# Folding the linear bias through the down projection on Pool instead of four thin matmuls, with a reordering of the diffusion stage on ScalarE and VectorE

A Trainium2 kernel in raw Bass, reviewed for correctness before it was run.

## The reference

~~~python
import numpy as np
import jax
import jax.numpy as jnp
def _softmax(x, axis=-1):
    return jax.nn.softmax(x, axis=axis)
def _gelu(x):
    return jax.nn.gelu(x, approximate=True)
def _silu(x):
    return jax.nn.silu(x)
def _sigmoid(x):
    return jax.nn.sigmoid(x)
def _layernorm(x, axis=-1, eps=1e-05):
    m = jnp.mean(x, axis=axis, keepdims=True)
    v = jnp.var(x, axis=axis, keepdims=True)
    return (x - m) / jnp.sqrt(v + eps)
def _scatter_add(tgt, idx, src, axis=0):
    return tgt.at[idx].add(src)
def _segment_sum(src, seg, n):
    return jax.ops.segment_sum(src, seg, n)
kernel_name = 'mk_cond_resid_d4_seqx_r2_d25dea'
def setup_inputs(seed: int=0):
    np.random.seed(seed)
    _w = jnp.asarray
    def _rec_inputs():
        import jax
        import jax.numpy as jnp
        _rk = jax.random.key(seed)
        x = 0.5 + 0.2887 * jax.random.normal(jax.random.fold_in(_rk, 1), (8, 1024, 512), jnp.float32)
        _lenS = 1024 - jax.random.randint(jax.random.fold_in(_rk, 7), (8,), 0, max(1, 1024 // 4) + 1, jnp.int32)
        _lenS2 = 1024 - jax.random.randint(jax.random.fold_in(_rk, 8), (8,), 0, max(1, 1024 // 4) + 1, jnp.int32)
        condB_zX = jax.random.uniform(jax.random.fold_in(_rk, 11), (8,), jnp.float32, 0.0, 0.983423)
        condB_zY = jax.random.uniform(jax.random.fold_in(_rk, 12), (8,), jnp.float32, 0.0, 0.979075)
        condB_zR = jax.random.uniform(jax.random.fold_in(_rk, 13), (8,), jnp.float32, 0.0, 0.9968)
        itok_B_0_2 = jax.random.randint(jax.random.fold_in(_rk, 14), (8,), 0, 3, jnp.int32)
        itok_B_0_7 = jax.random.randint(jax.random.fold_in(_rk, 15), (8,), 0, 8, jnp.int32)
        itok_B_0_6 = jax.random.randint(jax.random.fold_in(_rk, 16), (8,), 0, 7, jnp.int32)
        return (x, condB_zX, condB_zY, condB_zR, itok_B_0_2, itok_B_0_7, itok_B_0_6)
    x, condB_zX, condB_zY, condB_zR, itok_B_0_2, itok_B_0_7, itok_B_0_6 = _rec_inputs()
    def _L0_cond_setup():
        import jax, jax.numpy as jnp
        import numpy as np
        key = jax.random.key(seed)
        k1, k2, k3, k4 = jax.random.split(key, 4)
        B, H, W = (64, 512, 512)
        return {'y': jax.random.uniform(k1, (B, H, W), dtype=jnp.float32), 'zX': jax.random.uniform(k2, (B, 1), dtype=jnp.float32), 'zY': jax.random.uniform(k3, (B, 1), dtype=jnp.float32), 'zR': jax.random.uniform(k4, (B, 1), dtype=jnp.float32), 'dx': 1, 'dy': 1}
    _L0_cond_all = _L0_cond_setup()
    _L0_cond_in = {k: v for k, v in _L0_cond_all.items() if k in ()}
    del _L0_cond_all
    def _L1_cond_setup():
        import jax, jax.numpy as jnp
        import numpy as np
        NEG_INF = -1e+30
        key = jax.random.key(seed)
        k1, k2, k3, k4, k5 = jax.random.split(key, 5)
        B, S, D, A = (16, 512, 512, 128)
        hidden = jax.random.normal(k1, (B, S, D), dtype=jnp.float32)
        W1 = jax.random.normal(k2, (D, A), dtype=jnp.float32) / np.sqrt(D)
        b1 = jax.random.normal(k3, (A,), dtype=jnp.float32) * 0.01
        v = jax.random.normal(k4, (A,), dtype=jnp.float32) / np.sqrt(A)
        prompt_type_ids = jax.random.randint(k5, (B,), 0, 3, dtype=jnp.int32)
        return {'hidden': hidden, 'W1': W1, 'b1': b1, 'v': v, 'prompt_type_ids': prompt_type_ids}
    _L1_cond_all = _L1_cond_setup()
    _L1_cond_in = {k: v for k, v in _L1_cond_all.items() if k in ('W1', 'b1', 'v')}
    del _L1_cond_all
    def _L2_cond_setup():
        import jax, jax.numpy as jnp
        import numpy as np
        S, O, H = (8, 512, 512)
        B, N = (32, 256)
        key = jax.random.key(seed)
        k1, k2, k3, k4 = jax.random.split(key, 4)
        x = jax.random.normal(k1, (B, N, H), dtype=jnp.float32)
        subject_id = jax.random.randint(k2, (B,), 0, S)
        wbound = jnp.sqrt(2.0 / 6.0) * jnp.sqrt(3.0 / H)
        weight = jax.random.uniform(k3, (S, O, H), minval=-wbound, maxval=wbound, dtype=jnp.float32)
        bbound = 1.0 / jnp.sqrt(H)
        bias = jax.random.uniform(k4, (S, O), minval=-bbound, maxval=bbound, dtype=jnp.float32)
        return {'x': x, 'subject_id': subject_id, 'weight': weight, 'bias': bias}
    _L2_cond_all = _L2_cond_setup()
    _L2_cond_in = {k: v for k, v in _L2_cond_all.items() if k in ('weight', 'bias')}
    del _L2_cond_all
    def _L3_cond_setup():
        import jax, jax.numpy as jnp
        import numpy as np
        N_PROFILES = 8
        HIDDEN = 512
        BOTTLENECK = 128
        EPS = 1e-05
        key = jax.random.key(seed)
        ks = jax.random.split(key, 8)
        B, S, H, K, P = (16, 1024, HIDDEN, BOTTLENECK, N_PROFILES)
        down_w = jax.random.normal(ks[0], (P, H, K), dtype=jnp.float32) * (1.0 / np.sqrt(H))
        down_b = jax.random.normal(ks[1], (P, K), dtype=jnp.float32) * 0.01
        up_w = jax.random.normal(ks[2], (P, K, H), dtype=jnp.float32) * (1.0 / np.sqrt(K))
        up_b = jax.random.normal(ks[3], (P, H), dtype=jnp.float32) * 0.01
        ln_g = jnp.ones((P, H), dtype=jnp.float32)
        ln_b = jnp.zeros((P, H), dtype=jnp.float32)
        hidden = jax.random.normal(ks[4], (B, S, H), dtype=jnp.float32)
        profile_ids = jax.random.randint(ks[5], (B,), 0, P)
        return {'hidden': hidden, 'profile_ids': profile_ids, 'down_w': down_w, 'down_b': down_b, 'up_w': up_w, 'up_b': up_b, 'ln_g': ln_g, 'ln_b': ln_b}
    _L3_cond_all = _L3_cond_setup()
    _L3_cond_in = {k: v for k, v in _L3_cond_all.items() if k in ('down_w', 'down_b', 'up_w', 'up_b', 'ln_g', 'ln_b')}
    del _L3_cond_all
    return {'x': x, 'condB_zX': condB_zX, 'condB_zY': condB_zY, 'condB_zR': condB_zR, 'itok_B_0_2': itok_B_0_2, 'itok_B_0_7': itok_B_0_7, 'itok_B_0_6': itok_B_0_6, 'L1_cond_W1': _L1_cond_in['W1'], 'L1_cond_b1': _L1_cond_in['b1'], 'L1_cond_v': _L1_cond_in['v'], 'L2_cond_weight': _L2_cond_in['weight'], 'L2_cond_bias': _L2_cond_in['bias'], 'L3_cond_down_w': _L3_cond_in['down_w'], 'L3_cond_down_b': _L3_cond_in['down_b'], 'L3_cond_up_w': _L3_cond_in['up_w'], 'L3_cond_up_b': _L3_cond_in['up_b'], 'L3_cond_ln_g': _L3_cond_in['ln_g'], 'L3_cond_ln_b': _L3_cond_in['ln_b']}
def reference(x, condB_zX, condB_zY, condB_zR, itok_B_0_2, itok_B_0_7, itok_B_0_6, L1_cond_W1, L1_cond_b1, L1_cond_v, L2_cond_weight, L2_cond_bias, L3_cond_down_w, L3_cond_down_b, L3_cond_up_w, L3_cond_up_b, L3_cond_ln_g, L3_cond_ln_b):
    import jax
    import jax.numpy as jnp
    def _L0_cond_ref(y, zX, zY, zR, dx, dy):
        import jax, jax.numpy as jnp
        import numpy as np
        yp_x = jnp.pad(y, ((0, 0), (0, 0), (1, 1)), mode='reflect')
        lap_x = (yp_x[:, :, :-2] - 2.0 * y + yp_x[:, :, 2:]) / (dx * dx)
        yp_y = jnp.pad(y, ((0, 0), (1, 1), (0, 0)), mode='reflect')
        lap_y = (yp_y[:, :-2, :] - 2.0 * y + yp_y[:, 2:, :]) / (dy * dy)
        du_dt = zX[:, :, None] * lap_x + zY[:, :, None] * lap_y + zR[:, :, None] * y * (1.0 - y)
        return du_dt
    def _L1_cond_ref(hidden, W1, b1, v, prompt_type_ids):
        import jax, jax.numpy as jnp
        import numpy as np
        NEG_INF = -1e+30
        B, S, D = hidden.shape
        attn_in = jnp.tanh(jnp.einsum('bsd,da->bsa', hidden, W1) + b1)
        scores = jnp.einsum('bsa,a->bs', attn_in, v)
        idx = jnp.arange(S)
        j = idx[:, None]
        l = idx[None, :]
        prefix_m = l <= j
        postfix_m = l >= j
        cloze_m = l != j
        pt = prompt_type_ids[:, None, None]
        mask = jnp.where(pt == 0, prefix_m[None], jnp.where(pt == 1, postfix_m[None], cloze_m[None]))
        masked_scores = jnp.where(mask, scores[:, None, :], NEG_INF)
        p = jax.nn.softmax(masked_scores, axis=-1)
        cnt = jnp.sum(mask, axis=-1).astype(hidden.dtype)
        pooled = jnp.einsum('bjl,bld->bjd', p, hidden) / cnt[..., None]
        return pooled
    def _L2_cond_ref(x, subject_id, weight, bias):
        import jax, jax.numpy as jnp
        import numpy as np
        S, O, H = (8, 512, 512)
        B, N = (32, 256)
        W = weight[subject_id]
        b = bias[subject_id]
        y = jnp.einsum('bnh,boh->bno', x, W) + b[:, None, :]
        return y
    def _L3_cond_ref(hidden, profile_ids, down_w, down_b, up_w, up_b, ln_g, ln_b):
        import jax, jax.numpy as jnp
        import numpy as np
        N_PROFILES = 8
        HIDDEN = 512
        BOTTLENECK = 128
        EPS = 1e-05
        Wd = down_w[profile_ids]
        bd = down_b[profile_ids][:, None]
        Wu = up_w[profile_ids]
        bu = up_b[profile_ids][:, None]
        g = ln_g[profile_ids][:, None]
        b = ln_b[profile_ids][:, None]
        z = jax.nn.relu(jnp.einsum('bsh,bhk->bsk', hidden, Wd) + bd)
        y = hidden + jnp.einsum('bsk,bkh->bsh', z, Wu) + bu
        mu = jnp.mean(y, axis=-1, keepdims=True)
        var = jnp.mean(jnp.square(y - mu), axis=-1, keepdims=True)
        return (y - mu) * jax.lax.rsqrt(var + EPS) * g + b
    x = x + _L0_cond_ref(x, condB_zX[:, None], condB_zY[:, None], condB_zR[:, None], 1, 1)
    x = x + _L1_cond_ref(x, L1_cond_W1, L1_cond_b1, L1_cond_v, itok_B_0_2)
    x = x + _L2_cond_ref(x, itok_B_0_7, L2_cond_weight, L2_cond_bias)
    x = x + _L3_cond_ref(x, itok_B_0_6, L3_cond_down_w, L3_cond_down_b, L3_cond_up_w, L3_cond_up_b, L3_cond_ln_g, L3_cond_ln_b)
    return x
_drawn_inputs = setup_inputs
def setup_inputs(seed=0):
    import zlib
    import numpy as np
    out = dict(_drawn_inputs(seed))
    spreads = {'L3_cond_ln_g': (1.0, 0.2), 'L3_cond_ln_b': (0.0, 0.1)}
    factors = {'L1_cond_W1': 8.0,
     'L1_cond_b1': 8.0,
     'L1_cond_v': 8.0,
     'L3_cond_down_b': 8.0,
     'L3_cond_up_b': 7.821}
    for name, (base, spread) in spreads.items():
        noise = np.random.default_rng([zlib.crc32(name.encode()), seed]).standard_normal(out[name].shape)
        drawn = base * np.exp(spread * noise) if base else spread * noise
        out[name] = jnp.asarray(drawn.astype(out[name].dtype))
    for name, factor in factors.items():
        out[name] = (out[name] * factor).astype(out[name].dtype)
    return out
~~~

## The kernel before

This version passed the check below.

Parts that the change does not touch are left out, as marked.

~~~python
from contextlib import ExitStack
import numpy as np
import concourse.bass as bass
from concourse import mybir
F32 = mybir.dt.float32
F32R = mybir.dt.float32r
I32 = mybir.dt.int32
ALU = mybir.AluOpType
ACT = mybir.ActivationFunctionType
AX = mybir.AxisListType
P = 128
BIG = -1.0e30
EPS = 1e-5
TABLE = 7
Z_X, Z_Y, CENTRE, MINUS_R, IS_PREFIX, IS_POSTFIX, IS_CLOZE = range(7)
def wait_past(eng, sem, count):
    if isinstance(count, int) and count <= 0:
        return
    eng.wait_ge(sem, count)
class Chain:
    def __init__(self, sem, per_batch):
        self.sem, self.per_batch, self.n = sem, per_batch, 0
# ... lines 23 to 30 left out
def build(nc, x, condB_zX, condB_zY, condB_zR, itok_B_0_2, itok_B_0_7, itok_B_0_6,
          L1_W1, L1_b1, L1_v, L2_w, L2_b, L3_dw, L3_db, L3_uw, L3_ub, L3_g, L3_b, out):
    B, S, D = x.shape
    A = L1_W1.shape[1]
    NJ = S // P
    KD = D // P
    NC = NJ // 2
    NSUB, NPROF = L2_w.shape[0], L3_dw.shape[0]
    assert A == P and NJ == 8 and KD == 4
    HALF = S // 2
    NB = NJ * NJ
    MASK = P + NB + NJ
    YB, XB, OB = 3, 2, 4
    with ExitStack() as ctx:
        def sb(name, shape, dt=F32):
            return ctx.enter_context(nc.sbuf_tensor(name, shape, dt))
        def ps(name, cols):
            return ctx.enter_context(nc.psum_tensor(name, [P, cols], F32))
        def sem(name):
            return ctx.enter_context(nc.semaphore(name))
        ident = sb("ident", [P, P])
        masks = sb("masks", [P, 3, MASK])
        ones = sb("ones", [P, P])
        v_col = sb("v_col", [P, 1])
        b1_col = sb("b1_col", [P, 1])
# ... lines 56 to 71 left out
        prod = sb("prod", [P, 2, NJ, NJ])
        x2f = sb("x2f", [P, 2, S])
        x1, x1t, x2h, x2l = [], [], [], []
        for q in range(2):
            with nc.sbuf_tensor(f"x1t{q}", [P, KD, S], F32) as a:
                x1t.append(a)
            x2l.append(sb(f"x2l{q}", [P, KD, S], F32R))
            with nc.sbuf_tensor(f"x1{q}", [P, KD, NJ, P], F32) as a:
                x1.append(a)
            x2h.append(sb(f"x2h{q}", [P, KD, S], F32R))
        wn = sb("wn", [P, KD, D])
        wth = sb("wth", [P, KD, D], F32R)
        wtl = sb("wtl", [P, KD, D], F32R)
        wd = sb("wd", [P, KD, P])
        vh = sb("vh", [P, KD, P], F32R)
        vl = sb("vl", [P, KD, P], F32R)
        wu = sb("wu", [P, D])
        wuh = sb("wuh", [P, 2, D], F32R)
        wul = sb("wul", [P, 2, D], F32R)
        b_col = sb("b_col", [P, KD])
        bd_col = sb("bd_col", [P, 1])
        bz = sb("bz", [P, 1])
        up_bias = sb("up_bias", [P, D])
        ln_bias = sb("ln_bias", [P, D])
        g_row = sb("g_row", [P, 2, D])
        bias_all = sb("bias_all", [P, 2, D])
        delta = sb("delta", [P, D])
        zf = x2f[:, 0, :]
        zh = sb("zh", [P, S], F32R)
        zl = sb("zl", [P, S], F32R)
        x3 = sb("x3", [P, XB, D])
        o_sb = sb("o_sb", [P, OB, D])
        strip = o_sb[:, 0, 0:P + 2]
        beside = o_sb[:, 0, 2 * P:3 * P]
        ends = o_sb[0:2 * NJ, 1:3, :].rearrange("p i (j m) -> p (i j) m", m=P)
        edges = o_sb[0:2 * NJ, 3, :]
        own0 = x2f[:, :, :].rearrange("p i (j d) -> p i j d", j=2)
        stats = sb("stats", [P, OB, 6])
        mv = sb("mv", [P, OB, 2])
        norm = sb("norm", [P, 2 * OB + 2])
        ve, rstd = norm[:, 0:OB], norm[:, OB:2 * OB]
        minus_half, carrier = norm[:, 2 * OB:2 * OB + 1], norm[:, 2 * OB + 1:2 * OB + 2]
        ys = [ps(f"y{i}", D) for i in range(YB)]
        NF = 5
        front_ps = ctx.enter_context(nc.psum_tensor("front_ps", [P, NF, 512], F32))
        pair_a = front_ps[:, 0:2, :].rearrange("p b n -> p (b n)")
        pair_b = front_ps[:, 2:4, :].rearrange("p b n -> p (b n)")
        cbank = front_ps[:, 4, :]
        HIDDEN = (slice(0, HALF), slice(HALF, HALF + 2 * P), slice(HALF + 2 * P, S))
        hidden_ps = (cbank, cbank[:, 0:2 * P], pair_a[:, 0:2 * P])
        row_ps = [ys[0][:, :], ys[1][:, :], ys[2][:, :], cbank, ys[0][:, :], ys[1][:, :], ys[2][:, :], ys[0][:, :]]
        W_PARTS = ((0, 1), (2,), (3,))
        w_ps = (pair_b, cbank, cbank)
        SN, ZG = cbank[:, 0:NJ], cbank[:, NJ:2 * NJ]
        BZ = pair_a[:, 512:513]
        GROUPS = ((0, 3), (3, 6), (6, 8))
        GROUP_BANK = ((0, 1, 2), (3, 4, 2))
        GROUP_ORDER = (2, 0, 1)
        NG = len(GROUPS)
# ... lines 131 to 134 left out
        MI = cols(NJ)
        MDIAG, MCAR, M, NEGM = cols(NJ), cols(NJ), cols(NJ), cols(NJ)
        KM = cols(NB)
        ARG = cols(2 * NJ + NB)
        EX = cols(2 * NJ + NB)
        E_ROW, KAP, ALH = EX[:, 0:NJ], EX[:, NJ:NJ + NB], EX[:, NJ + NB:]
        ZD, CC, ZT, RZ, AL = cols(NJ), cols((KD + 1) * NJ), cols(NJ), cols(NJ), cols(NJ)
# ... lines 142 to 152 left out
        cur_ready = sem("cur_ready")
        wt_loaded = sem("wt_loaded")
        row_loaded = sem("row_loaded")
        up_loaded = sem("up_loaded")
# ... lines 157 to 174 left out
        g_ps = sem("g_ps")
        cc_ready = sem("cc_ready")
        al_ready = sem("al_ready")
        pn_ready = sem("pn_ready")
        al_ps = sem("al_ps")
        pt_ps = sem("pt_ps")
        alb_ready = sem("alb_ready")
        pt_ready = sem("pt_ready")
        p_mm = sem("p_mm")
        x2s = sem("x2s")
        x2h_ready = sem("x2h_ready")
        x2l_ready = sem("x2l_ready")
        x2l_last = sem("x2l_last")
        wn_ready = sem("wn_ready")
        v_ps = sem("v_ps")
        vh_ready = sem("vh_ready")
        vl_ready = sem("vl_ready")
        bz_ps = sem("bz_ps")
        bz_ready = sem("bz_ready")
        wt_ps = sem("wt_ps")
        wth_ready = sem("wth_ready")
        wtl_ready = sem("wtl_ready")
        wuh_ready = sem("wuh_ready")
        wul_ready = sem("wul_ready")
        bias_ready = sem("bias_ready")
        g_loaded = sem("g_loaded")
        z_ps = sem("z_ps")
        zf_ready = sem("zf_ready")
        zl_ready = sem("zl_ready")
        y_ps = sem("y_ps")
        delta_ready = sem("delta_ready")
        shifted = sem("shifted")
        y_seeded = sem("y_seeded")
        x3_ready = sem("x3_ready")
        u_ps = sem("u_ps")
        y_free = sem("y_free")
        last_sum = sem("last_sum")
# ... lines 212 to 225 left out
        CREDIT = NJ
        LAST, FIRST_LAST = B - 1, 2
        CONST_DMAS, SCALAR_DMAS, CONST_MADE = 3, 4, 3
        X_DMAS = [5] + [2] * (NC - 1)
        BELOW_DMAS = [1] * (NC - 1) + [4]
# ... lines 231 to 245 left out
        def _(sp):
            def col(a):
                return a.rearrange("(p o) -> p o", o=1)
            def spread(a):
                return a.rearrange("(o b) -> o b", o=1).to_broadcast([P, B])
            def load_scalars():
                for q, z in enumerate((condB_zX, condB_zY, condB_zR)):
# ... lines 253 to 288 left out
            def load_rows(n):
# ... lines 290 to 294 left out
                for dst, row in ((bias_all[:, n % 2, :], L2_b[bass.ds(subject, 1), :]),
                                 (up_bias[:, :], L3_ub[bass.ds(profile, 1), :]),
                                 (ln_bias[:, :], L3_b[bass.ds(profile, 1), :])):
                    sp.dma_start(dst, row.to_broadcast([P, D])).then_inc(row_loaded, 16)
            def load_up(n):
                profile = token(itok_B_0_6, n, NPROF)
# ... lines 301 to 303 left out
            def load_linear(n):
                subject = token(itok_B_0_7, n, NSUB)
                profile = token(itok_B_0_6, n, NPROF)
                wait_past(sp, wt_ps, 3 * n)
                wait_past(sp, bz_ps, n)
                sp.dma_start(wn[:, :, :], L2_w[bass.ds(subject, 1), :, :].rearrange(
                    "s (k p) h -> p (s k) h", p=P)).then_inc(wt_loaded, 16)
                sp.dma_start(wd[:, :, :], L3_dw[bass.ds(profile, 1), :, :].rearrange(
                    "s (k p) h -> p (s k) h", p=P)).then_inc(wt_loaded, 16)
                sp.dma_start(b_col[:, :], L2_b[bass.ds(subject, 1), :].rearrange(
                    "s (k p) -> p (s k)", p=P), allow_slow_non_contiguous=True).then_inc(wt_loaded, 16)
                wait_past(sp, bz_ready, n)
                sp.dma_start(bd_col[:, :], L3_db[bass.ds(profile, 1), :].rearrange("s p -> p s")
                             ).then_inc(wt_loaded, 16)
            def load_scale(n, q):
                profile = token(itok_B_0_6, n, NPROF)
# ... lines 320 to 351 left out
        def _(pool):
            own = [0]
            def link(ins):
                own[0] += 1
                ins.then_inc(pool_own, 1)
                pool.wait_ge(pool_own, own[0])
            def diagonals():
# ... lines 359 to 367 left out
                pool.wait_ge(ends_made, 1)
                link(pool.memset(ident[:, :], 0.0))
                pool.affine_select(out=ident[:, :], in_=ident[:, :], compare_op=ALU.not_equal, fill=1.0,
                                   base=0, pattern=[[-1, P]], channel_multiplier=1).then_inc(const_made, 1)
            def constants():
                link(pool.memset(masks[:, :, :], 0.0))
                for kind, (op, sign) in enumerate(((ALU.is_ge, 1), (ALU.is_ge, -1), (ALU.not_equal, 1))):
                    own_block = masks[:, kind, 0:P]
                    link(pool.affine_select(out=own_block, in_=own_block, compare_op=op, fill=BIG,
                                            base=0, pattern=[[-sign, P]], channel_multiplier=sign))
                for kind, (op, sign) in enumerate(((ALU.is_gt, 1), (ALU.is_gt, -1), (ALU.not_equal, 1))):
                    pairs = masks[:, kind, P:P + NB].rearrange("p (a b) -> p a b", b=NJ)
                    link(pool.affine_select(out=pairs, in_=pairs, compare_op=op, fill=BIG, base=0,
                                            pattern=[[sign, NJ], [-sign, NJ]], channel_multiplier=0))
                count = [masks[:, kind, P + NB:MASK] for kind in range(3)]
                link(pool.iota(iota_i[:, :], pattern=[[P, NJ]], base=1, channel_multiplier=1))
                link(pool.tensor_copy(count[0], iota_i[:, :]))
                link(pool.tensor_scalar(count[1], count[0], -1.0, float(S + 1), ALU.mult, ALU.add))
                link(pool.memset(count[2], float(S - 1)))
                link(pool.tensor_tensor(masks[:, 0, :], masks[:, 0, :], masks[:, 2, :], ALU.subtract))
                pool.tensor_tensor(masks[:, 1, :], masks[:, 1, :], masks[:, 2, :],
                                   ALU.subtract).then_inc(const_made, 1)
                link(pool.memset(ones[:, :], 1.0))
                pool.memset(minus_half[:, :], -0.5).then_inc(const_made, 1)
            def add_below(m, c):
# ... lines 393 to 409 left out
                pool.wait_ge(halo, NC * m + c + 1)
                wait_past(pool, l0_done, NC * m + c - 1)
                pool.tensor_tensor(xd[:, c % 2, :, :], xn[:, c, :, 0:D], xn[:, c, :, 2:D + 2],
                                   ALU.add).then_inc(pool_a, 1)
            def first_left_and_right(c):
                pool.wait_ge(halo, c + 1)
                wait_past(pool, scaled_rows, c - 1)
                pool.tensor_tensor(xd[:, c % 2, :, :], xn[:, c, :, 0:D], xn[:, c, :, 2:D + 2],
                                   ALU.add).then_inc(pool_a, 1)
            def add_biases(n):
                pool.wait_ge(row_loaded, 48 * n + 48)
                both = bias_all[:, n % 2, :]
                pool.tensor_tensor(both, both, up_bias[:, :], ALU.add).then_inc(bias_ready, 1)
            def make_delta(n):
                pool.wait_ge(row_loaded, 48 * n + 48)
                wait_past(pool, scaled, NJ * n)
                pool.tensor_tensor(delta[:, :], ln_bias[:, :], up_bias[:, :],
                                   ALU.subtract).then_inc(delta_ready, 1)
            def root(b, t):
                r = t % OB
                pool.wait_ge(ve_ready, NJ * b + t + 1)
                pool.tensor_tensor(rstd[:, r:r + 1], ve[:, r:r + 1], minus_half[:, :],
                                   ALU.pow).then_inc(rstd_ready, 1)
            def finish(b, t):
                pool.wait_ge(scaled, NJ * b + t + 1)
                pool.wait_ge(base_stored[t % XB], 16 * (NJ // XB * b + t // XB) + 32)
                pool.dma_start(out[bass.ds(b, 1), blk(t), :].rearrange("b p d -> p (b d)"),
                               o_sb[:, t % OB, :], accum_op=ALU.add).then_inc(stored[t % OB], 16)
            def left_and_right_behind(m, c):
                pool.wait_ge(around, NC * (m - 1) + c)
                left_and_right(m, c)
            def rest_up(n, q):
                pool.wait_ge(wuh_ready, n + 1)
                pool.tensor_tensor(wul[:, q, :], wu[:, :], wuh[:, q, :].bitcast(F32),
                                   ALU.subtract).then_inc(wul_ready, 1)
            def rest_x2(n, q, k):
                assert k < KD - 1
                pool.wait_ge(x2h_ready, KD * n + k + 1)
                pool.wait_ge(x2s, NG * (KD * n + k + 1))
                pool.tensor_tensor(x2l[q][:, k, :], x2f[:, k % 2, :], x2h[q][:, k, :].bitcast(F32),
                                   ALU.subtract).then_inc(x2l_ready, 1)
            def program(b, n, m, q):
                if n is None and m is None:
                    root(b, 1)
                    finish(b, 0)
                    root(b, 2)
                    finish(b, 1)
                    for t in range(3, NJ):
                        root(b, t)
                    return
                if n is None and b is None:
                    for c in range(NC):
                        first_left_and_right(c)
                    constants()
                    pool.wait_ge(rows_summed, NJ)
                    open_slots()
                    rest_up(m, 1 - q)
                    return
                if b is not None:
                    root(b, 1)
                if m is not None:
                    add_below(m, 0)
                    add_below(m, 1)
                    add_below(m, 2)
                    add_below(m, 3)
                if b is not None:
                    finish(b, 0)
                    root(b, 2)
                if m is not None:
                    left_and_right(m, 0)
                if b is not None:
                    finish(b, 1)
                    root(b, 3)
                if m is not None:
                    left_and_right_behind(m, 1)
# ... lines 485 to 494 left out
                if b is not None:
                    root(b, 5)
                    finish(b, 3)
                if m is not None:
                    left_and_right(m, 2)
                if b is not None:
                    finish(b, 4)
                    root(b, 6)
                if m is not None:
                    left_and_right(m, 3)
                if b is not None:
                    root(b, 7)
                    finish(b, 5)
                if n is not None:
                    root(n, 0)
                if b is not None:
                    finish(b, 6)
                if m is not None:
                    rest_up(m, 1 - q)
                if b is not None:
                    finish(b, 7)
                if n is not None:
                    make_delta(n)
            def open_slots():
                for slot in range(OB):
                    pool.dma_start(o_sb[0:1, slot, :], L3_g[0:1, :]).then_inc(stored[slot], 16)
            diagonals()
            run(pool, program)
        @block.tensor
        def _(pe):
            mm = pe.matmul
            def split_product(dst, parts, first, last):
                for q, (lhs, rhs) in enumerate(parts):
                    ins = mm(dst, lhs, rhs, start=first and q == 0, stop=last and q == len(parts) - 1,
                             skip_group_check=True)
                return ins
            def transpose_x1(n, q, c):
# ... lines 532 to 540 left out
            def sum_rows(t):
                pe.wait_ge(x_loaded[t // 2], 16)
                if t >= 4:
                    pe.wait_ge(rows_taken, (1, 2, 3, 5)[t - 4])
                mm(row_ps[t], beside, xn[:, t // 2, t % 2, 1:D + 1], start=True, stop=False, skip_group_check=True)
                if t == 0:
                    pe.wait_ge(ends_made, 1)
                    pe.wait_ge(edges_in, 64)
                mm(row_ps[t], ends[:, t, :], edges, start=False, stop=True, skip_group_check=True
                   ).then_inc(rows_summed, 1)
            def score_hidden(n, q, part):
# ... lines 552 to 557 left out
                for k in range(KD):
                    ins = mm(hidden_ps[part], w1[:, k, :], x1t[q][:, k, HIDDEN[part]],
                             start=k == 0, stop=k == KD - 1)
                ins.then_inc(h_ps, 1)
            def spread_scores(n, h):
                pe.wait_ge(x1t_ready, NC * n + 3)
                for part in ((0,), (1, 2))[h]:
                    pe.wait_ge(th_ready, 3 * n + part + 1)
                    ins = mm(pair_b[:, HIDDEN[part]], v_col[:, 0:1].to_broadcast([P, P]), th[:, HIDDEN[part]],
                             start=True, stop=True)
                ins.then_inc(sc_ps, 1)
            def scores_by_row(n, h):
                pe.wait_ge(th_ready, 3 * n + h + 2)
                for j in range(4 * h, 4 * h + 4):
                    ins = mm(SN[:, j:j + 1], th[:, blk(j)], v_col[:, :], start=True, stop=True)
                ins.then_inc(sn_ps, 1)
            def down_through_w(n):
                pe.wait_ge(wn_ready, n + 1)
                pe.wait_ge(th_ready, 3 * n + 3)
                for hb in range(KD):
                    for ob in range(KD):
                        ins = mm(pair_a[:, blk(hb)], wn[:, ob, blk(hb)], wd[:, ob, :],
                                 start=ob == 0, stop=ob == KD - 1)
                ins.then_inc(v_ps, 1)
                for ob in range(KD):
                    ins = mm(BZ, wd[:, ob, :], b_col[:, ob:ob + 1], start=ob == 0, stop=ob == KD - 1)
                ins.then_inc(bz_ps, 1)
            def block_sums(n):
                pe.wait_ge(ex_ready, n + 1)
                mm(ZG, ones[:, :], E_ROW, start=True, stop=True).then_inc(g_ps, 1)
            def transpose_w(n, part):
                if part == 0:
                    pe.wait_ge(x2s, KD * NG * (n + 1))
                for hb in W_PARTS[part]:
                    if hb == 3:
                        pe.wait_ge(wtl_ready, 3 * n + 2)
                    for ob in range(KD):
                        ins = pe.transpose(w_ps[part][:, (hb - W_PARTS[part][0]) * D + ob * P:
                                                      (hb - W_PARTS[part][0]) * D + (ob + 1) * P],
                                           wn[:, ob, blk(hb)], ident[:, :])
                ins.then_inc(wt_ps, 1)
            def transpose_p(n, h):
                pe.wait_ge(pn_ready, 2 * n + h + 1)
                pe.wait_ge(vl_ready, n + 1)
                pe.wait_ge(bz_ready, n + 1)
# ... lines 603 to 605 left out
            def transpose_alpha(n):
                pe.wait_ge(al_ready, n + 1)
                pe.wait_ge(sb_read, 2 * n + 2)
                for j in range(NJ):
                    ins = pe.transpose(pair_b[:, blk(j)], AL[:, j:j + 1].to_broadcast([P, P]), ident[:, :])
                ins.then_inc(al_ps, 1)
            def pool_blocks(n, q, k, groups):
                for g in groups:
# ... lines 614 to 622 left out
                    for j in range(j0, j1):
                        o = (j - j0) * (P + 1)
                        ins = mm(front_ps[:, GROUP_BANK[k % 2][g], o:o + P + 1], x1[q][:, k, j, :],
                                 pt[:, j, :], start=True, stop=True)
                if g == NG - 1:
                    ins.then_inc(p_mm, 1)
            def adapter_down(n, q):
                pe.wait_ge(x2s, KD * NG * n + 3 * NG)
                pe.wait_ge(vl_ready, n + 1)
                for h, ks in ((0, (0, 1, 2)), (1, (0, 1, 2)), (0, (3,)), (1, (3,))):
                    for k in ks:
                        if h == 0:
                            pe.wait_ge(*((x2l_last, n + 1) if k == KD - 1 else (x2l_ready, (KD - 1) * n + k + 1)))
                        ins = split_product(pair_a[:, half(h)], (
                            (vh[:, k, :], x2h[q][:, k, half(h)]), (vl[:, k, :], x2h[q][:, k, half(h)]),
# ... lines 638 to 769 left out
        def _(act):
# ... lines 771 to 790 left out
            def centre(m, c):
                act.wait_ge(around, NC * (m - 1) + c + 1)
                act.activation(xd[:, c % 2, :, :], xn[:, c, :, 1:D + 1], ACT.Identity,
                               bias=cur[:, CENTRE:CENTRE + 1], scale=cur[:, MINUS_R:MINUS_R + 1]
                               ).then_inc(c_done, 1)
            def keep_x1t(n, q, c):
                act.wait_ge(xt_ps, NC * n + c + 1)
                wait_past(act, y_ps, NJ * (n - 2) + 2 * c + 2)
# ... lines 799 to 841 left out
            def round_x2(n, q, k):
                act.wait_ge(x2s, NG * (KD * n + k + 1))
                copy(x2h[q][:, k, :], x2f[:, k % 2, :]).then_inc(x2h_ready, 1)
            def adapter_relu(n, h):
                act.wait_ge(bz_ready, n + 1)
# ... lines 847 to 878 left out
            def program(b, n, m, q):
# ... lines 880 to 965 left out
                    store_base(b, 7)
                if n is not None:
                    seed(n, 0)
                    round_w(n, 0)
                    round_w(n, 1)
                if m is not None:
                    scale_rows(m, 2)
                    centre(m, 1)
                if n is not None:
                    adapter_relu(n, 0)
                    round_w(n, 2)
                    adapter_relu(n, 1)
                if m is not None:
                    keep_x1t(m, 1 - q, 0)
                if n is not None:
                    seed(n, 1)
                if m is not None:
                    scale_rows(m, 3)
                    centre(m, 2)
                    keep_x1t(m, 1 - q, 1)
                    centre(m, 3)
                if n is not None:
                    keep_x3(n, 0)
                    store_base(n, 0)
                if n is not None:
                    keep_x3(n, 1)
                    store_base(n, 1)
                if m is not None:
                    hidden(m, 0)
                    keep_x1t(m, 1 - q, 2)
                    keep_x1t(m, 1 - q, 3)
                    hidden(m, 1)
                    hidden(m, 2)
                    round_up(m, 1 - q)
                if n is not None:
                    seed(n, 2)
                    seed(n, 3)
            run(act, program)
# ... lines 1004 to 1008 left out
        def _(dve):
# ... lines 1010 to 1014 left out
            def make_table():
                made = [0]
                def link(ins):
                    made[0] += 1
                    ins.then_inc(dve_setup, 1)
                    dve.wait_ge(dve_setup, made[0])
                link(dve.memset(up_bias[:, :], 0.0))
                dve.wait_ge(strip_made, 1)
                dve.tensor_tensor(beside, strip[:, 0:P], strip[:, 2:P + 2],
                                  ALU.add).then_inc(beside_made, 1)
                dve.wait_ge(scalars_in, 16 * SCALAR_DMAS)
                zx, zy, zr = (raw3[:, q, :] for q in range(3))
                link(dve.tensor_copy(tok_f[:, :], tok_i[:, :]))
                link(dve.tensor_copy(table[:, Z_X:Z_Y + 1, :], raw3[:, 0:2, :]))
                link(dve.tensor_scalar(table[:, MINUS_R, :], zr, -1.0, None, ALU.mult))
                link(dve.tensor_scalar(table[:, IS_PREFIX, :], tok_f[:, :], 0.0, None, ALU.is_equal))
                link(dve.tensor_scalar(table[:, IS_POSTFIX, :], tok_f[:, :], 1.0, None, ALU.is_equal))
                centre, cloze = table[:, CENTRE, :], table[:, IS_CLOZE, :]
                link(dve.tensor_scalar(centre, zx, -2.0, 1.0, ALU.mult, ALU.add))
                link(dve.scalar_tensor_tensor(out=centre, in0=zy, scalar=-2.0, in1=centre,
                                              op0=ALU.mult, op1=ALU.add))
                link(dve.tensor_tensor(centre, centre, zr, ALU.add))
                link(dve.tensor_scalar(cloze, table[:, IS_PREFIX, :], -1.0, 1.0, ALU.mult, ALU.add))
                dve.tensor_tensor(cloze, cloze, table[:, IS_POSTFIX, :], ALU.subtract).then_inc(table_made, 1)
                dve.wait_ge(table_made, 1)
# ... lines 1040 to 1045 left out
            def take_mask(n):
                opening.mark(dve.scalar_tensor_tensor(
                    out=mask[:, :], in0=masks[:, 1, :], scalar=cur[:, IS_POSTFIX:IS_POSTFIX + 1],
                    in1=masks[:, 2, :], op0=ALU.mult, op1=ALU.add))
                opening.wait(dve, n)
                opening.mark(dve.scalar_tensor_tensor(
                    out=mask[:, :], in0=masks[:, 0, :], scalar=cur[:, IS_PREFIX:IS_PREFIX + 1],
                    in1=mask[:, :], op0=ALU.mult, op1=ALU.add))
            def add_around(m, c):
                dve.wait_ge(scaled_rows, NC * m + c + 1)
                dve.wait_ge(pool_a, NC * m + c + 1)
# ... lines 1057 to 1068 left out
            def first_times_x(c):
                dve.wait_ge(c_done, c + 1)
                dve.tensor_tensor(own0[:, c % 2, :, :], own0[:, c % 2, :, :], xn[:, c, :, 1:D + 1],
                                  ALU.mult).then_inc(own_done, 1)
            def first_diffuse(q, c):
                dve.wait_ge(own_done, c + 1)
                dve.tensor_tensor(x1[q][:, :, 2 * c:2 * c + 2, :].rearrange("p k j i -> p j k i"),
                                  own0[:, c % 2, :, :].rearrange("p j (k i) -> p j k i", i=P),
                                  xu[:, c, :, :].rearrange("p j (k i) -> p j k i", i=P),
                                  ALU.add).then_inc(l0_done, 1)
            def times_x(m, c):
                dve.wait_ge(c_done, NC * m + c + 1)
                dve.tensor_tensor(xd[:, c % 2, :, :], xd[:, c % 2, :, :], xn[:, c, :, 1:D + 1],
                                  ALU.mult).then_inc(own_done, 1)
            def diffuse(m, q, c):
                dve.wait_ge(own_done, NC * m + c + 1)
# ... lines 1085 to 1089 left out
            def add_identity(n):
                dve.wait_ge(wt_loaded, 64 * n + 64)
                diagonal = wn[:, :, :].rearrange("p k h -> p (k h)")
                three = diagonal[:, 0:3 * (D + P)].rearrange("p (k c) -> p k c", c=D + P)[:, :, 0:P]
# ... lines 1094 to 1109 left out
            def maxima(n):
# ... lines 1111 to 1125 left out
                wait_past(dve, p_exp, n)
                dve.tensor_scalar(NEGM, M, -1.0, None, ALU.mult).then_inc(negm_ready, 1)
                dve.tensor_tensor(ARG[:, NJ + NB:], MCAR, M, ALU.subtract).then_inc(arg_ready, 1)
            def rest_v(n):
# ... lines 1130 to 1139 left out
            def row_weights(n):
# ... lines 1141 to 1150 left out
                wait_past(dve, al_ps, n)
                dve.tensor_tensor(AL, ALH, RZ, ALU.mult).then_inc(al_ready, 1)
            def probabilities(n, h):
                for j in range(4 * h, 4 * h + 4):
# ... lines 1155 to 1158 left out
            def adapter_bias(n):
                dve.wait_ge(bz_ps, n + 1)
                wait_past(dve, zf_ready, 4 * n)
                dve.tensor_tensor(bz[:, :], BZ, bd_col[:, :], ALU.add).then_inc(bz_ready, 1)
            def rest_w(n, part):
                lo, hi = W_PARTS[part][0], W_PARTS[part][-1] + 1
# ... lines 1165 to 1180 left out
            def add_carry(n, k, g):
                if g == GROUP_ORDER[0]:
                    wait_past(dve, x2h_ready, KD * n + k - 1)
                    wait_past(dve, *((x2l_last, n) if k == 1 else (x2l_ready, (KD - 1) * n + max(k - 1, 0))))
                    if k == 0:
                        dve.wait_ge(alb_ready, n + 1)
# ... lines 1187 to 1195 left out
            def rest_x2_last(n, q):
                dve.wait_ge(x2h_ready, KD * n + KD)
                dve.wait_ge(x2s, KD * NG * (n + 1))
                dve.tensor_tensor(x2l[q][:, KD - 1, :], x2f[:, (KD - 1) % 2, :],
                                  x2h[q][:, KD - 1, :].bitcast(F32), ALU.subtract).then_inc(x2l_last, 1)
            def rest_z(n, h):
                dve.wait_ge(zf_ready, 4 * n + 2 * h + 2)
# ... lines 1203 to 1219 left out
            def subtract_mean(b, q, t):
                dve.wait_ge(g_loaded, 16 * b + 16)
                dve.scalar_tensor_tensor(out=o_sb[:, t % OB, :], in0=bank(b, t)[:, :],
                                         scalar=mv[:, t % OB, 0:1], in1=g_row[:, q, :],
                                         op0=ALU.subtract, op1=ALU.mult).then_inc(y_free, 1)
            def close(b, t):
                dve.wait_ge(rstd_ready, NJ * b + t + 1)
# ... lines 1227 to 1229 left out
                dve.scalar_tensor_tensor(out=o, in0=o, scalar=root, in1=delta[:, :],
                                         op0=ALU.mult, op1=ALU.add).then_inc(scaled, 1)
            def add_delta(t):
                dve.wait_ge(x3_ready, NJ * LAST + t + 1)
# ... lines 1234 to 1236 left out
            def sum_last(t):
# ... lines 1238 to 1241 left out
                dve.scalar_tensor_tensor(out=o, in0=o, scalar=rstd[:, t % OB:t % OB + 1], in1=x3[:, t % XB, :],
                                         op0=ALU.mult, op1=ALU.add).then_inc(last_sum, 1)
            def program(b, n, m, q):
                if n is None and m is None:
# ... lines 1246 to 1281 left out
                if m is not None:
                    take_scalars(m)
                if b is not None:
                    close(b, 0)
                    moments(b, 2)
                    close(b, 1)
                    moments(b, 3)
                    subtract_mean(b, 1 - q, 2)
                    close(b, 2)
                if n is not None:
                    carry_products(n, 0)
                    carry_sums(n, 0)
                if m is not None:
                    add_around(m, 0)
                if n is not None:
                    add_carry(n, 0, 2)
                    add_carry(n, 0, 0)
                    add_carry(n, 0, 1)
                if m is not None:
                    times_x(m, 0)
                if n is not None:
                    carry_products(n, 1)
                    carry_sums(n, 1)
                    add_carry(n, 1, 2)
                    add_carry(n, 1, 0)
                if b is not None:
                    subtract_mean(b, 1 - q, 3)
                if n is not None:
                    carry_products(n, 2)
                    add_carry(n, 1, 1)
                    carry_sums(n, 2)
                if b is not None:
                    moments(b, 4)
                if n is not None:
                    add_carry(n, 2, 2)
                if b is not None:
                    subtract_mean(b, 1 - q, 4)
                if n is not None:
                    carry_products(n, 3)
                    add_carry(n, 2, 0)
                    carry_sums(n, 3)
                    add_carry(n, 2, 1)
                    add_carry(n, 3, 2)
                    add_carry(n, 3, 0)
                    add_carry(n, 3, 1)
                if b is not None:
                    moments(b, 5)
                    subtract_mean(b, 1 - q, 5)
                if n is not None:
                    rest_x2_last(n, q)
                if b is not None:
                    close(b, 3)
                if m is not None:
                    diffuse(m, 1 - q, 0)
                if b is not None:
                    close(b, 4)
                if n is not None:
                    rest_w(n, 0)
                if m is not None:
                    add_around(m, 1)
                if n is not None:
                    rest_w(n, 1)
                if b is not None:
                    moments(b, 6)
                    subtract_mean(b, 1 - q, 6)
                if m is not None:
                    times_x(m, 1)
                    diffuse(m, 1 - q, 1)
                if n is not None:
                    rest_w(n, 2)
                if b is not None:
                    moments(b, 7)
                    subtract_mean(b, 1 - q, 7)
                if m is not None:
                    add_around(m, 2)
                if n is not None:
                    rest_z(n, 0)
                if m is not None:
                    add_around(m, 3)
                    times_x(m, 2)
                    diffuse(m, 1 - q, 2)
                    times_x(m, 3)
                    diffuse(m, 1 - q, 3)
                if n is not None:
# ... lines 1366 to 1387 left out
_INS = ["x", "condB_zX", "condB_zY", "condB_zR", "itok_B_0_2", "itok_B_0_7", "itok_B_0_6",
        "L1_cond_W1", "L1_cond_b1", "L1_cond_v", "L2_cond_weight", "L2_cond_bias", "L3_cond_down_w",
        "L3_cond_down_b", "L3_cond_up_w", "L3_cond_up_b", "L3_cond_ln_g", "L3_cond_ln_b"]
def kernel(**inputs):
# ... lines 1392 to 1395 left out
    for name in _INS:
        a = np.ascontiguousarray(inputs[name])
        arrays[f"in_{name}"] = a
        args.append(nc.dram_tensor(f"in_{name}", a.shape, mybir.dt.from_np(a.dtype),
                                   kind="ExternalInput").ap())
    out = nc.dram_tensor("out_0", inputs["x"].shape, F32, kind="ExternalOutput").ap()
# ... lines 1402 to 1404 left out
~~~

## The change

The four one-column matmuls that multiplied `wd` by `b_col` are replaced. Pool forms the products, adds the four blocks in a tree into `wb`, and TensorE finishes with one matmul against a column of ones. `wb` borrows row 1 of `x2f`, which is idle between the last residual of one batch and the first carry of the next, so no SBUF is added. On VectorE, `add_around(m, 1)` moves earlier and `times_x(m, 0)` later, and on ScalarE `keep_x1t(m, 1 - q, 1)` goes ahead of `centre(m, 2)`, to shorten stalls.

~~~diff
--- before.py
+++ after.py
@@ -96,8 +96,9 @@
         g_row = sb("g_row", [P, 2, D])
         bias_all = sb("bias_all", [P, 2, D])
         delta = sb("delta", [P, D])
         zf = x2f[:, 0, :]
+        wb = x2f[:, 1, 0:KD * P]
         zh = sb("zh", [P, S], F32R)
         zl = sb("zl", [P, S], F32R)
         x3 = sb("x3", [P, XB, D])
         o_sb = sb("o_sb", [P, OB, D])
@@ -189,8 +190,9 @@
         v_ps = sem("v_ps")
         vh_ready = sem("vh_ready")
         vl_ready = sem("vl_ready")
         bz_ps = sem("bz_ps")
+        wb_ready = sem("wb_ready")
         bz_ready = sem("bz_ready")
         wt_ps = sem("wt_ps")
         wth_ready = sem("wth_ready")
         wtl_ready = sem("wtl_ready")
@@ -424,8 +426,17 @@
                 pool.wait_ge(row_loaded, 48 * n + 48)
                 wait_past(pool, scaled, NJ * n)
                 pool.tensor_tensor(delta[:, :], ln_bias[:, :], up_bias[:, :],
                                    ALU.subtract).then_inc(delta_ready, 1)
+            def down_bias(n):
+                pool.wait_ge(wt_loaded, 64 * n + 64)
+                wait_past(pool, x2l_last, n)
+                wait_past(pool, bz_ps, n)
+                link(pool.tensor_tensor(wb[:, :].rearrange("p (k a) -> p k a", k=KD), wd[:, :, :],
+                                        b_col[:, :].rearrange("p (k o) -> p k o", o=1
+                                        ).to_broadcast([P, KD, P]), ALU.mult))
+                link(pool.tensor_tensor(wb[:, 0:2 * P], wb[:, 0:2 * P], wb[:, 2 * P:4 * P], ALU.add))
+                pool.tensor_tensor(wb[:, 0:P], wb[:, 0:P], wb[:, P:2 * P], ALU.add).then_inc(wb_ready, 1)
             def root(b, t):
                 r = t % OB
                 pool.wait_ge(ve_ready, NJ * b + t + 1)
                 pool.tensor_tensor(rstd[:, r:r + 1], ve[:, r:r + 1], minus_half[:, :],
@@ -462,8 +473,9 @@
                         first_left_and_right(c)
                     constants()
                     pool.wait_ge(rows_summed, NJ)
                     open_slots()
+                    down_bias(m)
                     rest_up(m, 1 - q)
                     return
                 if b is not None:
                     root(b, 1)
@@ -509,8 +521,9 @@
                     root(n, 0)
                 if b is not None:
                     finish(b, 6)
                 if m is not None:
+                    down_bias(m)
                     rest_up(m, 1 - q)
                 if b is not None:
                     finish(b, 7)
                 if n is not None:
@@ -578,11 +591,10 @@
                     for ob in range(KD):
                         ins = mm(pair_a[:, blk(hb)], wn[:, ob, blk(hb)], wd[:, ob, :],
                                  start=ob == 0, stop=ob == KD - 1)
                 ins.then_inc(v_ps, 1)
-                for ob in range(KD):
-                    ins = mm(BZ, wd[:, ob, :], b_col[:, ob:ob + 1], start=ob == 0, stop=ob == KD - 1)
-                ins.then_inc(bz_ps, 1)
+                pe.wait_ge(wb_ready, n + 1)
+                mm(BZ, wb[:, 0:P], ones[:, 0:1], start=True, stop=True).then_inc(bz_ps, 1)
             def block_sums(n):
                 pe.wait_ge(ex_ready, n + 1)
                 mm(ZG, ones[:, :], E_ROW, start=True, stop=True).then_inc(g_ps, 1)
             def transpose_w(n, part):
@@ -980,10 +992,10 @@
                 if n is not None:
                     seed(n, 1)
                 if m is not None:
                     scale_rows(m, 3)
+                    keep_x1t(m, 1 - q, 1)
                     centre(m, 2)
-                    keep_x1t(m, 1 - q, 1)
                     centre(m, 3)
                 if n is not None:
                     keep_x3(n, 0)
                     store_base(n, 0)
@@ -1296,10 +1308,8 @@
                 if n is not None:
                     add_carry(n, 0, 2)
                     add_carry(n, 0, 0)
                     add_carry(n, 0, 1)
-                if m is not None:
-                    times_x(m, 0)
                 if n is not None:
                     carry_products(n, 1)
                     carry_sums(n, 1)
                     add_carry(n, 1, 2)
@@ -1315,8 +1325,10 @@
                 if n is not None:
                     add_carry(n, 2, 2)
                 if b is not None:
                     subtract_mean(b, 1 - q, 4)
+                if m is not None:
+                    add_around(m, 1)
                 if n is not None:
                     carry_products(n, 3)
                     add_carry(n, 2, 0)
                     carry_sums(n, 3)
@@ -1331,16 +1343,14 @@
                     rest_x2_last(n, q)
                 if b is not None:
                     close(b, 3)
                 if m is not None:
+                    times_x(m, 0)
                     diffuse(m, 1 - q, 0)
                 if b is not None:
                     close(b, 4)
                 if n is not None:
                     rest_w(n, 0)
-                if m is not None:
-                    add_around(m, 1)
-                if n is not None:
                     rest_w(n, 1)
                 if b is not None:
                     moments(b, 6)
                     subtract_mean(b, 1 - q, 6)
~~~

## The check

The check is the build for the chip, then a run in the instruction-level simulator with its race detector on. The run must end, and the outputs must be finite and agree with the reference within bounds. The ways it can end:

A. it passes
B. a data race: two accesses to the same memory (SBUF, PSUM or DRAM) that nothing orders, a PSUM bank conflict among them
C. a semaphore race: a wait that different increments can meet, or an increment or clear that is not ordered with a wait and can change what the wait sees
D. deadlock or hang: instructions wait on each other for ever, whether the build finds the cycle, the simulator stops, or the run times out
E. NaN or inf turns up in an output or on the way
F. wrong values: finite, but they differ from the reference by more than the check allows
G. a read of memory that was never written or still holds another tile's data, or an access out of bounds
H. the build refuses the kernel: no space, an operand or instruction that the hardware rules do not allow, or a check of the builder such as low-precision accumulation
I. the chip stops the program with an error

## The review, before the run

**Arithmetic, shapes and space.** `wb` has KD*P = 512 columns. The tree adds columns 256:512 onto 0:256, then 128:256 onto 0:128. `mm(BZ, wb[:, 0:P], ones[:, 0:1])` sums over partitions, giving the old Wdᵀb in fp32. `ones` is written and waited for on Pool before `wb_ready`. Pool touches only SBUF. Safe.

**`wd` and `b_col`.** `down_bias` waits `wt_loaded` 64n+64, which is all four DMAs. The next `load_linear` waits `bz_ps`, which follows `wb_ready`. Safe.

**`wb` against the same batch's carries.** `transpose_p` waits `bz_ready`, which follows `bz_ps`. `add_carry(n, 1, g)` should need the pooled product, so the BZ matmul has read `wb` by then. Safe.

**`wb` against the previous batch.** `wait_past(pool, x2l_last, n)` covers `rest_x2_last`, which itself waits for the last `x2h_ready`. Safe for n ≥ 1.

**`wb` in batch 0 (doubtful).** `own0` is also `x2f`, and `wb` is exactly `own0[:, 1, 0, :]`. `first_times_x` and `first_diffuse` use that slot for c = 1 and 3. For n = 0 the `x2l_last` and `bz_ps` waits vanish. Pool has otherwise waited on `halo` ≥ 4, `scaled_rows` ≥ 2 and `rows_summed` ≥ 8. All three must come before `first_diffuse(3)`, so none proves it finished. `wt_loaded` ≥ 64 helps only if the SP queue waited for `l0_done` = 4 before `load_linear(0)`. That function has no such wait at n = 0, and the SP order is not shown. `wait_past(pool, l0_done, NC)` is missing.

**`link` in the repeated program (least trusted).** `link` counts in Python: `own[0] += 1`, then `pool.wait_ge(pool_own, own[0])`. Until now its visible uses were set-up code that runs once. `down_bias` is called from `program`, which appears to be emitted inside a runtime loop:
- `wait_past` tests `isinstance(count, int)`.
- Batches are addressed by `bass.ds(b, 1)`.
- `Chain` carries a `per_batch` count and waits with `n`.

Let K be the count after set-up. Batches 0 and 1 wait for K+1 to K+4. If they are peeled and the body holds two steps, that body waits for K+5 to K+8.

On the body's first trip those waits are exact. On the second trip `pool_own` already stands at K+8, so `wait_ge(pool_own, K+5)` passes at once. The first add then reads `wb` while the multiply may still be writing it, and the second add has the same problem.

The GPSIMD page of the Trainium skill says an instruction's completion gates only what waits on its semaphore and does not hold back the next Pool instruction. The set-up code links same-partition Pool dependencies too. If so, a batch-scaled count (2n+1, 2n+2 on its own semaphore) or an explicit drain would be needed.

**Reordering on VectorE.** `add_around(m, 1)` needs `pool_a` NC*m+2. Pool reaches that after `root(b, 3)` and `finish(b, 1)`, both fed by earlier VectorE work. It also needs `scale_rows(m, 1)`, whose ScalarE position is hidden. If that followed `round_x2(n, 2)`, the two engines would deadlock. `times_x(m, 0)` still follows `centre(m, 0)` and precedes `diffuse(m, 0)`.

**Reordering on ScalarE.** `keep_x1t(m, 1)` needs `diffuse(m, 1)`, which depends on `centre(m, 1)` and not on `centre(m, 2)`. Besides `halo`, `left_and_right(m, 3)` waits only for `diffuse(m, 1)`. No cycle seen.

**TensorE waiting on `wb_ready`.** Pool reaches `down_bias(m)` after `root(n, 0)` and `finish(b, 6)`. ScalarE takes `keep_x3(n, 0)` and `keep_x3(n, 1)` before `hidden(m, 2)`, so those y products precede `th_ready` 3m+3 and hence `down_through_w(m)`. No cycle in the visible order.

Chances: A 16%, B 66%, C 3%, D 8%, E 1%, F 3%, G 1%, H 2%, I 0%.

Forecast: B

## The result

The version failed with a data race.

~~~text
RaceCondition: Single-core race (core 0)
WRITE(x2f) without proper synchronization with prior op READ(x2f) which is DVE instruction #29, but this WRITE is only synchronized with DVE instructions through #23.
Prior Instruction I-6125 : DVE TensorTensor wait:S[own_done]>=4 out=[dt.float32@x10_set+768:[[4096, 128], [128, 2], [1024, 4], [1, 128]]] in=[dt.float32@x2f_set+1024:[[2048, 128], [1, 1024]], dt.float32@xu_set+3072:[[4096, 128], [1, 1024]]] op=AluOpType.add  update:S[l0_done]++1
Current Instruction I-1250 :  PL TensorTensor wait:S[wt_loaded]>=64 out=[dt.float32@x2f_set+1024:[[2048, 128], [1, 512]]] in=[dt.float32@wd_set:[[512, 128], [1, 512]], dt.float32@b_col_set:[[4, 128], [1, 4], [0, 128]]] op=AluOpType.mult  update:S[pool_own]++1
~~~

## The repair

A later version passed the same check. Against the failing version:

~~~diff
--- before.py
+++ after.py
@@ -423,18 +423,20 @@
                 both = bias_all[:, n % 2, :]
                 pool.tensor_tensor(both, both, up_bias[:, :], ALU.add).then_inc(bias_ready, 1)
             def make_delta(n):
                 pool.wait_ge(row_loaded, 48 * n + 48)
                 wait_past(pool, scaled, NJ * n)
                 pool.tensor_tensor(delta[:, :], ln_bias[:, :], up_bias[:, :],
                                    ALU.subtract).then_inc(delta_ready, 1)
             def down_bias(n):
                 pool.wait_ge(wt_loaded, 64 * n + 64)
+                if n == 0:
+                    pool.wait_ge(l0_done, NC)
                 wait_past(pool, x2l_last, n)
                 wait_past(pool, bz_ps, n)
                 link(pool.tensor_tensor(wb[:, :].rearrange("p (k a) -> p k a", k=KD), wd[:, :, :],
                                         b_col[:, :].rearrange("p (k o) -> p k o", o=1
                                         ).to_broadcast([P, KD, P]), ALU.mult))
                 link(pool.tensor_tensor(wb[:, 0:2 * P], wb[:, 0:2 * P], wb[:, 2 * P:4 * P], ALU.add))
                 pool.tensor_tensor(wb[:, 0:P], wb[:, 0:P], wb[:, P:2 * P], ALU.add).then_inc(wb_ready, 1)
             def root(b, t):
                 r = t % OB
~~~

## Why

**The fault.** The new buffer is a second name for memory that batch 0's diffusion still uses. `wb = x2f[:, 1, 0:KD * P]` covers elements 1024 to 1535 of each partition of `x2f`, which is `[P, 2, S]` with S = 1024. The older alias `own0 = x2f[:, :, :].rearrange("p i (j d) -> p i j d", j=2)` covers all of `x2f`, so `wb` is exactly `own0[:, 1, 0, :]`. In the prologue `first_times_x(c)` and `first_diffuse(q, c)` use `own0[:, c % 2, :, :]`, so c = 1 and c = 3 use the row that `wb` borrows.

`down_bias(n)` opens with three waits. For n = 0 two of them vanish: `wait_past(pool, x2l_last, n)` and `wait_past(pool, bz_ps, n)` both meet `if isinstance(count, int) and count <= 0: return`. The remaining one, `pool.wait_ge(wt_loaded, 64 * n + 64)`, asks only whether the four DMAs of `load_linear(0)` have landed. It says nothing of the diffusion.

**Reading the message.** The current instruction is on Pool, waits for `S[wt_loaded]>=64`, multiplies `wd` by a broadcast `b_col`, and writes 512 elements at `x2f_set+1024`. That is the first product of `down_bias(0)`.

The prior instruction is on DVE, waits for `S[own_done]>=4`, reads `x2f_set+1024` and `xu_set+3072`, and writes `x10_set+768`. In `first_diffuse` the wait is `c + 1`, the `xu` offset is 1024c and the `x1` offset is 2c × 128. All three give c = 3.

That DVE instruction is #29, and Pool is ordered with DVE only through #23. Pool's earlier prologue waits, such as `scaled_rows` to 2 in `first_left_and_right(3)` and `rows_summed` to 8, do not reach #29. Pool's write may therefore land before or during that read.

**The repair.** It adds `if n == 0:` and `pool.wait_ge(l0_done, NC)`. NC is 4, and `first_diffuse` increments `l0_done` once for each c, on the reading instruction itself. The value 4 is reached only when the c = 3 read is complete. That read itself waited for `own_done` ≥ 4, so `first_times_x(3)`, which writes the same row, is also behind it.

This is a cure: it orders the two accesses rather than hiding them. The limit to batch 0 fits the code, since the later diffusion works in `xd` (`times_x`), and for n ≥ 1 the `x2l_last` wait covers the previous batch's use of row 1 of `x2f`.

**What has nothing to do with it.** The repair leaves alone the single matmul against `ones`, the moved `add_around(m, 1)`, `times_x(m, 0)` and `keep_x1t(m, 1 - q, 1)`, and the `link` calls in `down_bias`. The repaired version passed with all of them, so none caused a failure in this check.

**Not settled.** Nothing identifies DVE #23, or which Pool wait reaches it. Whether `link`'s Python-side count is exact for every batch depends on `run`, whose body is not printed. The passing run shows only that the check found no fault there.

## On a chip

Harm is possible on a chip. The skill's architecture overview says that engines run in parallel and that unsynchronised access to the same memory is a real hazard, so Pool could replace the reaction-and-centre term that `first_diffuse` adds for row block 6 of batch 0, or, if `first_times_x(3)` lies past DVE #23, it could overwrite the bias products. Whether Pool really gets there early enough depends on timing, of which no run on a chip is shown.

## The review in hindsight

The forecast letter was right, and the step "`wb` in batch 0 (doubtful)" describes the race that the tool reported. That step resolved `wb` to `own0[:, 1, 0, :]`, named c = 1 and 3, saw that the two `wait_past` calls vanish at n = 0, and wrote that `wait_past(pool, l0_done, NC)` is missing. The repair adds that wait for batch 0.

The flaw is the ranking. The review called "`link` in the repeated program" the place least to be trusted, building on "If they are peeled and the body holds two steps", an assumption about `run` that no printed line confirms. The repair left `link` as it was and the check passed. The aliasing case needed no such assumption on the Pool and DVE side: `own0`, `first_diffuse`, `down_bias` and `wait_past` are all printed. Its one open condition, whether the SP queue holds `load_linear(0)` back until the diffusion is done, was stated correctly, and the tool message shows that no such order existed.

## What to carry to other kernels

When a change puts a new temporary into an existing buffer, list every alias of that buffer, including those used only in the prologue, and find the wait that puts each last access before the new write. Evaluate each guard at the first trip: a helper that skips counts of zero or less gives no order there, so whatever used the memory before the loop must be ordered by something else, such as another wait or an explicit drain. A wait on input DMAs proves that the operands have arrived, not that the destination is free, unless the queue that issued them had first waited for the destination's earlier users.
